# Deeper row ring for the expert FFN, double-buffered routing offsets with one scatter per step, and an earlier first block table

A Trainium2 kernel in raw Bass, reviewed for correctness before it was run.

## The reference

~~~python
import numpy as np
import jax
import jax.numpy as jnp
def _softmax(x, axis=-1):
    return jax.nn.softmax(x, axis=axis)
def _gelu(x):
    return jax.nn.gelu(x, approximate=True)
def _silu(x):
    return jax.nn.silu(x)
def _sigmoid(x):
    return jax.nn.sigmoid(x)
def _layernorm(x, axis=-1, eps=1e-05):
    m = jnp.mean(x, axis=axis, keepdims=True)
    v = jnp.var(x, axis=axis, keepdims=True)
    return (x - m) / jnp.sqrt(v + eps)
def _scatter_add(tgt, idx, src, axis=0):
    return tgt.at[idx].add(src)
def _segment_sum(src, seg, n):
    return jax.ops.segment_sum(src, seg, n)
kernel_name = 'mk_xattn_ffn_d1_seqx_r8_43a415'
def setup_inputs(seed: int=0):
    np.random.seed(seed)
    _w = jnp.asarray
    def _rec_inputs():
        import jax
        import jax.numpy as jnp
        _rk = jax.random.key(seed)
        x = -0.0002928 + 1 * jax.random.normal(jax.random.fold_in(_rk, 1), (128, 64, 128), jnp.float32)
        _lenS = 64 - jax.random.randint(jax.random.fold_in(_rk, 7), (128,), 0, max(1, 64 // 4) + 1, jnp.int32)
        _lenS2 = 64 - jax.random.randint(jax.random.fold_in(_rk, 8), (128,), 0, max(1, 64 // 4) + 1, jnp.int32)
        _ctx_1024P = jax.random.normal(jax.random.fold_in(_rk, 11), (128, 16, 128), jnp.float32)
        _ctx_1024c = jax.random.dirichlet(jax.random.fold_in(_rk, 511), 0.3 * jnp.ones((16,), jnp.float32), (128, 64))
        _ctx_1024t = jnp.einsum('bsk,bkd->bsd', _ctx_1024c, _ctx_1024P)
        _ctx_1024t = _ctx_1024t * jax.lax.rsqrt(jnp.mean(jnp.square(_ctx_1024t)) + 1e-12) * 0.953939
        ctx_1024 = -1.39393e-06 + 0.999914 * (_ctx_1024t + 0.3 * jax.random.normal(jax.random.fold_in(_rk, 611), (128, 64, 128), jnp.float32))
        return (x, ctx_1024)
    x, ctx_1024 = _rec_inputs()
    def _L0_xattn_setup():
        import jax, jax.numpy as jnp
        import numpy as np
        D_MODEL = 128
        NUM_HEADS = 16
        D_K = D_MODEL // NUM_HEADS
        def _split_heads(x, B, S):
            return x.reshape(B, S, NUM_HEADS, D_K).transpose(0, 2, 1, 3)
        key = jax.random.key(seed)
        ks = jax.random.split(key, 12)
        B, S, D = (2, 256, D_MODEL)
        s = 1.0 / np.sqrt(D)
        inp = {'Q': jax.random.normal(ks[0], (B, S, D), jnp.float32), 'K': jax.random.normal(ks[1], (B, S, D), jnp.float32), 'V': jax.random.normal(ks[2], (B, S, D), jnp.float32), 'Wq': jax.random.normal(ks[3], (D, D), jnp.float32) * s, 'bq': jax.random.normal(ks[4], (D,), jnp.float32) * s, 'Wk': jax.random.normal(ks[5], (D, D), jnp.float32) * s, 'bk': jax.random.normal(ks[6], (D,), jnp.float32) * s, 'Wv': jax.random.normal(ks[7], (D, D), jnp.float32) * s, 'bv': jax.random.normal(ks[8], (D,), jnp.float32) * s, 'Wo': jax.random.normal(ks[9], (D, D), jnp.float32) * s, 'bo': jax.random.normal(ks[10], (D,), jnp.float32) * s}
        return inp
    _L0_xattn_all = _L0_xattn_setup()
    _L0_xattn_in = {k: v for k, v in _L0_xattn_all.items() if k in ('Wq', 'bq', 'Wk', 'bk', 'Wv', 'bv', 'Wo', 'bo')}
    del _L0_xattn_all
    def _L0_ffn_setup():
        import jax, jax.numpy as jnp
        import numpy as np
        D_MODEL, D_FF, N_EXP = (128, 512, 8)
        key = jax.random.key(seed)
        ks = jax.random.split(key, 8)
        s = lambda fan_in: 1.0 / np.sqrt(fan_in)
        x = jax.random.normal(ks[0], (4, 256, D_MODEL), dtype=jnp.float32)
        Wr = jax.random.uniform(ks[1], (N_EXP, D_MODEL), jnp.float32, -s(D_MODEL), s(D_MODEL))
        br = jax.random.uniform(ks[2], (N_EXP,), jnp.float32, -s(D_MODEL), s(D_MODEL))
        W1 = jax.random.uniform(ks[3], (N_EXP, D_FF, D_MODEL), jnp.float32, -s(D_MODEL), s(D_MODEL))
        b1 = jax.random.uniform(ks[4], (N_EXP, D_FF), jnp.float32, -s(D_MODEL), s(D_MODEL))
        W2 = jax.random.uniform(ks[5], (N_EXP, D_MODEL, D_FF), jnp.float32, -s(D_FF), s(D_FF))
        b2 = jax.random.uniform(ks[6], (N_EXP, D_MODEL), jnp.float32, -s(D_FF), s(D_FF))
        return {'x': x, 'Wr': Wr, 'br': br, 'W1': W1, 'b1': b1, 'W2': W2, 'b2': b2}
    _L0_ffn_all = _L0_ffn_setup()
    _L0_ffn_in = {k: v for k, v in _L0_ffn_all.items() if k in ('Wr', 'br', 'W1', 'b1', 'W2', 'b2')}
    del _L0_ffn_all
    return {'x': x, 'ctx_1024': ctx_1024, 'L0_xattn_Wq': _L0_xattn_in['Wq'], 'L0_xattn_bq': _L0_xattn_in['bq'], 'L0_xattn_Wk': _L0_xattn_in['Wk'], 'L0_xattn_bk': _L0_xattn_in['bk'], 'L0_xattn_Wv': _L0_xattn_in['Wv'], 'L0_xattn_bv': _L0_xattn_in['bv'], 'L0_xattn_Wo': _L0_xattn_in['Wo'], 'L0_xattn_bo': _L0_xattn_in['bo'], 'L0_ffn_Wr': _L0_ffn_in['Wr'], 'L0_ffn_br': _L0_ffn_in['br'], 'L0_ffn_W1': _L0_ffn_in['W1'], 'L0_ffn_b1': _L0_ffn_in['b1'], 'L0_ffn_W2': _L0_ffn_in['W2'], 'L0_ffn_b2': _L0_ffn_in['b2']}
def reference(x, ctx_1024, L0_xattn_Wq, L0_xattn_bq, L0_xattn_Wk, L0_xattn_bk, L0_xattn_Wv, L0_xattn_bv, L0_xattn_Wo, L0_xattn_bo, L0_ffn_Wr, L0_ffn_br, L0_ffn_W1, L0_ffn_b1, L0_ffn_W2, L0_ffn_b2):
    import jax
    import jax.numpy as jnp
    def _L0_xattn_ref(Q, K, V, Wq, bq, Wk, bk, Wv, bv, Wo, bo):
        import jax, jax.numpy as jnp
        import numpy as np
        D_MODEL = 128
        NUM_HEADS = 16
        D_K = D_MODEL // NUM_HEADS
        def _split_heads(x, B, S):
            return x.reshape(B, S, NUM_HEADS, D_K).transpose(0, 2, 1, 3)
        B, S, D = Q.shape
        q = _split_heads(Q @ Wq.T + bq, B, S)
        k = _split_heads(K @ Wk.T + bk, B, S)
        v = _split_heads(V @ Wv.T + bv, B, S)
        scale = 1.0 / np.sqrt(D_K).astype(np.float32)
        scores = jnp.einsum('bhqd,bhkd->bhqk', q, k) * scale
        probs = jax.nn.softmax(scores, axis=-1)
        out = jnp.einsum('bhqk,bhkd->bhqd', probs, v)
        out = out.transpose(0, 2, 1, 3).reshape(B, S, D)
        return out @ Wo.T + bo
    def _L0_ffn_ref(x, Wr, br, W1, b1, W2, b2):
        import jax, jax.numpy as jnp
        import numpy as np
        D_MODEL, D_FF, N_EXP = (128, 512, 8)
        B, S, D = x.shape
        xf = x.reshape(-1, D)
        logits = xf @ Wr.T + br
        expert_idx = jnp.argmax(logits, axis=-1)
        h = jax.nn.relu(jnp.einsum('td,efd->etf', xf, W1) + b1[:, None, :])
        y = jnp.einsum('etf,edf->etd', h, W2) + b2[:, None, :]
        out = y[expert_idx, jnp.arange(xf.shape[0])]
        return out.reshape(B, S, D)
    x = x + _L0_xattn_ref(_layernorm(x, axis=-1), ctx_1024, ctx_1024, L0_xattn_Wq, L0_xattn_bq, L0_xattn_Wk, L0_xattn_bk, L0_xattn_Wv, L0_xattn_bv, L0_xattn_Wo, L0_xattn_bo)
    x = x + _L0_ffn_ref(_layernorm(x, axis=-1), L0_ffn_Wr, L0_ffn_br, L0_ffn_W1, L0_ffn_b1, L0_ffn_W2, L0_ffn_b2)
    return x
_drawn_inputs = setup_inputs
def setup_inputs(seed=0):
    import zlib
    import numpy as np
    out = dict(_drawn_inputs(seed))
    spreads = {}
    factors = {'L0_xattn_bk': 8.0, 'L0_ffn_b1': 3.258}
    for name, (base, spread) in spreads.items():
        noise = np.random.default_rng([zlib.crc32(name.encode()), seed]).standard_normal(out[name].shape)
        drawn = base * np.exp(spread * noise) if base else spread * noise
        out[name] = jnp.asarray(drawn.astype(out[name].dtype))
    for name, factor in factors.items():
        out[name] = (out[name] * factor).astype(out[name].dtype)
    return out
~~~

## The kernel before

This version passed the check below.

Parts that the change does not touch are left out, as marked.

~~~python
import concourse.bass as bass
from concourse import mybir
from contextlib import ExitStack
import numpy as np
P = 128
D = 128
SEQ = 64
BATCH = 128
TOK = BATCH * SEQ
NT = TOK // P
GT = 4
NG = NT // GT
GW = GT * P
H = 16
DK = D // H
HP = H // 2
E = 8
F = 512
FC = F // P
CAP = TOK + P
NB = TOK // P + E - 1
PADS = NB - TOK // P
ROWS = E * CAP + PADS * P
ST = 8
NS = NT // ST
RR = 8
ID, MU, RS = D, D + 1, D + 2
RW = D + 4
WEW = F + FC + D
EPS = 1e-5
SCALE = float(1.0 / np.sqrt(np.float32(DK)))
C_ID, C_TRI, C_ONE, C_OWN, C_DEN, C_SEL, C_PREF, C_BASE, C_LIM, C_BLK, C_EPS, C_1H, C_LE, C_END = np.cumsum(
    [0, P, P, P, 2 * DK, GT * 64, GT * P, E, E, NT, NB, 1, ST, E * E]).tolist()
(W_Q, W_K, W_V, W_BQ, W_BK, W_O, W_BV, W_BO, W_R, W_BR, W_END) = np.cumsum(
    [0, D, D, D, 1, 1, D, P, D, E, E]).tolist()
def constants():
    c = np.zeros((P, C_END), np.float32)
    p = np.arange(P)
    c[:, C_ID:C_ID + P] = np.eye(P)
    c[:, C_TRI:C_TRI + P] = p[:, None] < p[None, :]
    c[:, C_ONE:C_ONE + P] = 1
# ... lines 42 to 51 left out
    c[:, C_LIM:C_LIM + NT] = P * np.arange(NT)
    c[:, C_BLK:C_BLK + NB] = np.arange(NB)
    c[:, C_EPS] = EPS
    c[:, C_1H:C_1H + ST] = 1.5
# ... lines 56 to 60 left out
L_RD = 7
L_MUL = 8
L_X1 = 9
M_BN = L_X1 + 1
M_MOM = M_BN + ST - 1
M_SEED = 18
M_INV = (19, 20)
M_TR = L_X1 + 2
M_LG = M_TR + 1
M_TOP = 21
M_HOT = 22
M_RANK = 22
M_POS = 23
M_OUT = 23
INV_STEPS = 12
RK = 2 * P + 2 * ST * E
JS = 6
SOON = 2
STEPS = NT - ST + M_OUT - SOON + ST // 2
LAST = NT - ST + M_POS - SOON
F0 = NT + 3
J1 = 4
NB1 = (ST * (J1 + 1) * P - E * (P - 1)) // P
class Step:
    def __init__(self, it, r, ring):
        self.it, self.r, self.ring = it, r, ring
        self.n = it * ring + r
    def back(self, k):
        q, r = divmod(self.r - k, self.ring)
        return Step(self.it + q if q else self.it, r, self.ring)
    def turn(self, k):
        return self.it * (self.ring // k) + self.r // k + 1
    def batch(self, m):
# ... lines 94 to 96 left out
        return None if isinstance(j, int) and not 0 <= j < NS else j
    def routing(self, m):
        j = self.batch(m)
        if j is not None and j < JS:
# ... lines 101 to 103 left out
def need(eng, sem, value):
    if not isinstance(value, int) or value > 0:
        eng.wait_ge(sem, value)
def steps(eng, first, last, ring, body, peel=0, tail=0):
    lo = -(-max(first, peel) // ring)
    hi = (last - tail) // ring
    for n in range(first, lo * ring):
        body(Step(n // ring, n % ring, ring))
    if hi - lo > 1:
        with eng.Fori(lo, hi) as it:
            for r in range(ring):
                body(Step(it, r, ring))
    else:
        hi = lo
    for n in range(hi * ring, last):
        body(Step(n // ring, n % ring, ring))
def each_step(body):
    for n in range(STEPS):
        body(Step(n // ST, n % ST, ST))
def build(nc, x, ctxT, wts, we, w2, con, pad, ids, out):
    f32, i32 = mybir.dt.float32, mybir.dt.int32
    ALU, ACT, AX = mybir.AluOpType, mybir.ActivationFunctionType, mybir.AxisListType
    x_v = x.rearrange("(t p) d -> p t d", p=P)
    rows = nc.dram_tensor("rows", (ROWS, RW), f32).ap()
    ctx = ExitStack()
    with ctx:
        def sb(name, *shape, dt=f32):
            return ctx.enter_context(nc.sbuf_tensor(name, list(shape), dt))
        def sem(name):
            return ctx.enter_context(nc.semaphore(name))
        def sems(name, n):
            return [sem(f"{name}{i}") for i in range(n)]
        X = sb("X", P, NT, RW)
        BIG = sb("BIG", P, 3 * TOK)
        QT = BIG[:, 0:TOK]
        KT = BIG[:, TOK:2 * TOK]
        V = BIG[:, 2 * TOK:3 * TOK]
        C = sb("C", P, C_END)
        ident = C[:, C_ID:C_ID + P]
        W = sb("W", P, W_END)
        WQ, WK, WV, WO, BV = (W[:, a:a + D] for a in (W_Q, W_K, W_V, W_O, W_BV))
        BO = W[:, W_BO:W_BO + D]
        BQK = W[:, W_BQ:W_BQ + 2]
        WR, BR = W[:, W_R:W_R + E], W[:, W_BR:W_BR + E]
# ... lines 148 to 150 left out
        HALF, Y, YY = sb("HALF", P, ST), sb("Y", P, ST), sb("YY", P, ST)
        SD2 = sb("SD2", P, ST)
        LG, PREF = sb("LG", P, ST, E), sb("PREF", P, ST, E)
        TOP = sb("TOP", P, ST)
        HOT = sb("HOT", P, ST + 1, E, dt=mybir.dt.bfloat16)
        COUNT = sb("COUNT", P, 2, P, dt=mybir.dt.bfloat16)
        BASE = sb("BASE", P, E)
        BASE1 = sb("BASE1", 1, E)
        NB2 = NB - NB1
        CMP = W[0:1, W_Q:W_Q + E * max(NB1, NB2)]
        TB = W[0:1, W_BV:W_BV + 2 * NB2].rearrange("p (a n) -> p a n", a=2)
        TE = C[0:1, C_TRI:C_TRI + 10 * E].rearrange("p (a e) -> p a e", a=10)
        TI = C[0:1, C_ONE:C_ONE + 2 * E].rearrange("p (a e) -> p a e", a=2).bitcast(i32)
        TABI = sb("TABI", 1, 2, 2, NB, dt=i32)
        DONE = sb("DONE", 1, E + 1)
        POS = sb("POS", P, ST + 1, E)
        DEST = sb("DEST", P, ST)
        STAT, MS = sb("STAT", P, GT, 6), sb("MS", P, 4, GT)
        MV = sb("MV", P, 2, 2, GT)
        SD, RSTD = sb("SD", P, 2, GT), sb("RSTD", P, GT)
        KM = sb("KM", P, 2, HP, GW)
        SB = sb("SB", P, 3, H * SEQ)
        MX = sb("MX", P, 2, H)
        PT = sb("PT", P, 2, HP, P)
        XN = SB[:].rearrange("p r (t d) -> p (r t) d", d=D)[:, 0:2 * GT, :].rearrange("p (r t) d -> p r t d", r=2)
        XNT = SB[:, 1, :].rearrange("p (r w) -> p r w", r=2)
        CT = PT[:].rearrange("p r (k a) d -> p (r k) (a d)", k=2)
        VP = sb("VP", P, 2, 2, HP, 32)
        NUM = sb("NUM", P, 8, P)
        RD = sb("RD", P, 2, P)
        OT = sb("OT", P, 2, P)
# ... lines 182 to 186 left out
            if len(shape) == 3:
                v = v.rearrange("p (a b c) -> p a b c", a=shape[0], b=shape[1])
            return v, at + n
        at = TOK
        PADR, at = big(at, RW)
        WE, at = big(at, E, WEW)
        assert at <= 2 * TOK
        at = 0
        RT, at = big(at, RR, RW)
        RN, at = big(at, 4, P)
        XT, at = big(at, 2, P)
        km = KM[:].rearrange("p r h k -> p (r h k)")
        W2 = km[:, 0:E * F].rearrange("p (e c d) -> p e c d", e=E, c=FC)
        WS = km[:, E * F:E * F + 4 * WEW].rearrange("p (r f) -> p r f", r=4)
        HT = SB[:, 0, :].rearrange("p (r f) -> p r f", r=2)
        YO = SB[:, 1, :].rearrange("p (r d) -> p r d", r=RR)
        assert at <= TOK
        IDS = sb("IDS", P, NT, dt=i32)
        DESTI = sb("DESTI", P, ST, dt=i32)
        CNTI = sb("CNTI", 1, E, dt=i32)
        PS = ctx.enter_context(nc.psum_tensor("PS", [P, 8 * 512], f32))
        def bank(k, n=1):
            return PS[:, 512 * k:512 * (k + n)]
        con_in, w_in, ids_in, w2_in = sem("con_in"), sem("w_in"), sem("ids_in"), sem("w2_in")
        x_in, ct_in = sems("x_in", 4), sems("ct_in", 4)
        stat_done, mv_done, sd_done, rstd_done, xn_done = (sem(n) for n in ("stat_done", "mv_done", "sd_done", "rstd_done", "xn_done"))
        xt_done, xnt_ready = sem("xt_done"), sem("xnt_ready")
        q_done, k_done, v_done = sem("q_done"), sem("k_done"), sem("v_done")
        q_kept, k_kept, v_kept = sem("q_kept"), sem("k_kept"), sem("v_kept")
        bo_mm, bo_ready, xb_done = sem("bo_mm"), sem("bo_ready"), sem("xb_done")
        zeroed, vp_clear, warm, km_first = sem("zeroed"), sem("vp_clear"), sem("warm"), sem("km_first")
        km_in = sems("km_in", 2)
        vp_done = sem("vp_done")
        s_done, mx_done, sub_done, exp_done = (sem(n) for n in ("s_done", "mx_done", "sub_done", "exp_done"))
        pt_done, pt_ready, od_done, rd_done, ot_ready = (sem(n) for n in ("pt_done", "pt_ready", "od_done", "rd_done", "ot_ready"))
        wo_done, x1_done = sem("wo_done"), sem("x1_done")
        spread_go = sem("spread_go")
        half_done, gap_done, half2, gap2 = (sem(n) for n in ("half_done", "gap_done", "half2", "gap2"))
        stat2, mv2, inv_step, scaled = (sem(n) for n in ("stat2", "mv2", "inv_step", "scaled"))
        num_kept, rdx_done, wr_mm, wr_ready = (sem(n) for n in ("num_kept", "rdx_done", "wr_mm", "wr_ready"))
        seed_step, sd2_done, inv2_done = sem("seed_step"), sem("sd2_done"), sem("inv2_done")
        id_done, xt2_done, x1t_ready = (sem(n) for n in ("id_done", "xt2_done", "x1t_ready"))
        lgp_done, lg_ready, top_done, eq_done, pref_done, best_done, hot_done = (
            sem(n) for n in ("lgp_done", "lg_ready", "top_done", "eq_done", "pref_done", "best_done", "hot_done"))
        rank_done, zero_row, pos_done, posm_done, dest_done, desti_done = (
            sem(n) for n in ("rank_done", "zero_row", "pos_done", "posm_done", "dest_done", "desti_done"))
        base_carry = sem("base_carry")
        routed, sent = sems("routed", 4), sem("sent")
        padr_in, pads_out = sem("padr_in"), sem("pads_out")
        cnt_ready, tab_step, tab_ready, early = sem("cnt_ready"), sem("tab_step"), sem("tab_ready"), sem("early")
        rt_in, ws_ready, y_out = sems("rt_in", RR), sem("ws_ready"), sems("y_out", RR)
        we_in, rn_done = sem("we_in"), sem("rn_done")
        bx_done, bxt_ready, h_done, hb_done, h_ready = (sem(n) for n in ("bx_done", "bxt_ready", "h_done", "hb_done", "h_ready"))
        y_done, yx_done, yo_ready = sem("y_done"), sem("yx_done"), sem("yo_ready")
        block = ctx.enter_context(nc.Block())
        @block.sync
        def _(sp):
            def load_group(s):
                def go(before):
                    if before:
                        sp.wait_ge(stat_done, s.n - 3)
                    sp.dma_start(X[:, bass.ds(s.n * GT, GT), 0:D], x_v[:, bass.ds(s.n * GT, GT), :]).then_inc(x_in[s.r], 16)
                    if isinstance(s.n, int) and s.n == 0:
                        sp.dma_start(C[:], con).then_inc(con_in, 16)
                        sp.dma_start(W[:], wts).then_inc(w_in, 16)
                        sp.dma_start(IDS[:], ids).then_inc(ids_in, 16)
                    if before:
                        sp.wait_ge(v_done, s.n - 3)
                        sp.wait_ge(k_done, s.n - 3)
                    sp.dma_start(CT[:, s.r, :], ctxT[:, bass.ds(s.n * GW, GW)]).then_inc(ct_in[s.r], 16)
                go(not isinstance(s.n, int) or s.n >= 4)
            steps(sp, 0, NG, 4, load_group, peel=4)
            sp.wait_ge(zeroed, 8)
            def spread(s):
# ... lines 261 to 263 left out
                sp.sem_inc(spread_go, 1)
                at = bass.ds(s.n * GW, GW)
                for g in range(2):
                    for j in range(HP):
                        own = slice(SEQ * g + DK * j, SEQ * g + DK * (j + 1))
                        sp.dma_start(KM[own, s.r, j, :], KT[own, at]).then_inc(km_in[s.r], 16)
            steps(sp, 1, NG, 2, spread, peel=2)
            for r in range(2):
                sp.wait_ge(km_in[r], 16 * H * (NG // 2 - 1 + r))
            sp.dma_start(PADR[:], pad).then_inc(padr_in, 16)
            sp.dma_start(WE[:], we).then_inc(we_in, 16)
            sp.wait_ge(s_done, NT - GT)
            sp.dma_start(W2, w2).then_inc(w2_in, 16)
            sp.wait_ge(padr_in, 16)
            for k in range(PADS):
                sp.dma_start(rows[E * CAP + k * P:E * CAP + (k + 1) * P, :], PADR[:]).then_inc(pads_out, 16)
            def load_block(part):
                def load(s):
                    whole = not isinstance(s.n, int)
                    if whole or s.n < NB:
                        row = sp.value_load(TABI[0:1, part, 0, bass.ds(s.n, 1)], min_val=0, max_val=ROWS - P)
                        need(sp, y_out[s.r], 16 * s.it)
                        sp.dma_start(RT[:, s.r, :], rows[bass.ds(row, P), :]).then_inc(rt_in[s.r], 16)
                return load
            sp.wait_ge(tab_ready, 1)
            sp.wait_ge(s_done, NT)
            for q in range(4):
                sp.wait_ge(routed[q], 16 * ST // 4 * (J1 + 1))
            steps(sp, 0, 3 * RR, RR, load_block(0), peel=RR)
            sp.wait_ge(cnt_ready, 1)
            for e in range(E):
                load_block(0)(Step(3, e, RR))
                end = sp.value_load(CNTI[0:1, e:e + 1], min_val=0, max_val=ROWS - P)
                sp.dma_start(rows[bass.ds(end, P), :], PADR[:]).then_inc(pads_out, 16)
            sp.wait_ge(tab_ready, 2)
            sp.wait_ge(pads_out, 16 * (PADS + E))
            for q in range(4):
                sp.wait_ge(routed[q], 16 * NT // 4)
            steps(sp, NB1, NB, RR, load_block(1), peel=NB1 + RR)
        @block.gpsimd
        def _(pool):
            pool.wait_ge(ids_in, 16)
            nc.gpsimd.tensor_copy(X[:, :, ID:ID + 1].bitcast(i32), IDS[:].unsqueeze(2)).then_inc(id_done, 1)
            nc.gpsimd.memset(X[:, :, RS + 1:RW], 0.0).then_inc(id_done, 1)
            pool.wait_ge(bo_ready, 1)
            clear = KM[:].rearrange("p r h k -> p (r h k)").rearrange("p (c w) -> p c w", c=8)
            def stage1(n):
                pool.wait_ge(xn_done, n + 1)
                g = X[:, n * GT:(n + 1) * GT, 0:D]
                nc.gpsimd.tensor_tensor(g, g, BO.unsqueeze(1).to_broadcast([P, GT, D]), ALU.add).then_inc(xb_done, 1)
                if n < 8:
                    nc.gpsimd.memset(clear[:, n, :], 0.0).then_inc(zeroed, 1)
                if n == 8:
                    nc.gpsimd.memset(VP[:], 0.0).then_inc(vp_clear, 1)
                    pool.wait_ge(zeroed, 4)
                    pool.wait_ge(k_kept, 1)
                if 8 <= n < 12:
                    for k in range(4 * (n - 8), 4 * (n - 7)):
                        g, j = divmod(k, HP)
                        own = slice(SEQ * g + DK * j, SEQ * g + DK * (j + 1))
                        pool.dma_start(KM[own, 0, j, :], KT[own, 0:GW]).then_inc(km_first, 16)
            for n in range(NG):
                stage1(n)
            pool.wait_ge(v_kept, NG)
            pool.wait_ge(vp_clear, 1)
            pool.wait_ge(id_done, 2)
            last_row, last_token = pool.to_reg(ROWS - 1), pool.to_reg(TOK - 1)
            def newton(j, first, last):
                for k in range(first, last):
                    turn, part = divmod(k, 4)
                    if part == 0:
                        op = nc.gpsimd.tensor_tensor(YY[:], Y[:], Y[:], ALU.mult)
                    elif part == 1:
                        op = nc.gpsimd.tensor_tensor(YY[:], YY[:], HALF[:], ALU.mult)
                    elif part == 2:
                        op = nc.gpsimd.tensor_tensor(YY[:], C[:, C_1H:C_1H + ST], YY[:], ALU.subtract)
                    else:
                        end = Y[:] if turn < INV_STEPS // 4 - 1 else X[:, bass.ds(j * ST, ST), RS]
                        op = nc.gpsimd.tensor_tensor(end, YY[:], Y[:], ALU.mult)
                    op.then_inc(inv_step, 1)
                    pool.wait_ge(inv_step, INV_STEPS * j + k + 1)
            def masks(s):
                j = s.batch(M_INV[0])
                if j is not None and j < JS:
                    pool.wait_ge(seed_step, 4 * j + 4)
                    newton(j, 0, 6)
                j = s.batch(M_INV[1])
                if j is not None and j < JS:
                    newton(j, 6, INV_STEPS)
                t = s.n - 1
                if 0 <= t < NT:
                    need(pool, od_done, t - 1)
                    for z in range(2):
                        dst = VP[:, t % 2].rearrange("p b (c z) m -> p (b c) z m", z=2)[:, :, z, 16 * z:16 * z + 16].rearrange("p g (r w) -> p g r w", w=DK)
                        v = V[:, bass.ds(t * P, P)].rearrange("p (g z w) -> p g z w", z=2, w=DK)[:, :, z, :].unsqueeze(2).to_broadcast([P, 8, 2, DK])
                        own = C[:, C_OWN:C_OWN + 2 * DK].rearrange("p (r w) -> p r w", w=DK).unsqueeze(1).to_broadcast([P, 8, 2, DK])
                        last = nc.gpsimd.tensor_tensor(dst, v, own, ALU.mult)
                    last.then_inc(vp_done, 1)
                j = s.routing(M_OUT)
                if j is not None:
                    pool.wait_ge(dest_done, j + 1)
                    for q in range(4):
                        need(pool, routed[q], 16 * (ST // 4) * j)
                    pool.sem_inc(sent, 1)
                    nc.gpsimd.tensor_copy(DESTI[:], DEST[:]).then_inc(desti_done, 1)
                    pool.wait_ge(desti_done, j + 1)
                    pool.sem_inc(sent, 1)
                for t in range(ST):
                    j = s.routing(M_OUT + t // 2)
                    if j is not None:
                        pool.sem_inc(sent, 1)
                        nc.gpsimd.indirect_dma_start(
                            out=rows, out_offset=bass.IndirectOffsetOnAxis(ap=DESTI[:, t:t + 1], axis=0),
                            in_=X[:, j * ST + t, :], in_offset=None,
                            bounds_check=last_row, oob_is_err=False).then_inc(routed[t % 4], 16)
            def home(s):
                pool.wait_ge(yo_ready, s.n + 1)
                pool.sem_inc(sent, 1)
                nc.gpsimd.indirect_dma_start(
                    out=out, out_offset=bass.IndirectOffsetOnAxis(ap=RT[:, s.r, ID:ID + 1].bitcast(i32), axis=0),
                    in_=YO[:, s.r, :], in_offset=None, bounds_check=last_token, oob_is_err=False).then_inc(y_out[s.r], 16)
            for n in range(STEPS):
                masks(Step(n // ST, n % ST, ST))
                if n >= F0 + 3:
                    k = n - F0 - 3
                    home(Step(k // RR, k % RR, RR))
            steps(pool, STEPS - F0 - 3, NB, RR, home)
            for r in range(RR):
                pool.wait_ge(y_out[r], 16 * len(range(r, NB, RR)))
        @block.scalar
        def _(act):
            act.wait_ge(warm, 1)
            nc.scalar.activation(MX[:, 0, 0:1], MX[:, 1, 0:1], ACT.Sqrt)
            act.wait_ge(con_in, 16)
            def root(n, dst, src, slots, mv, sd, rstd):
                need(act, rstd, n + 1 - slots)
                act.wait_ge(mv, n + 1)
                nc.scalar.activation(dst, src, ACT.Sqrt, bias=C[:, C_EPS:C_EPS + 1]).then_inc(sd, 1)
            def keep(t):
                whole = not isinstance(t.n, int)
                if whole or t.n < NG:
                    root(t.n, SD[:, t.r, :], MV[:, t.r, 1, :], 2, mv_done, sd_done, rstd_done)
# ... lines 406 to 415 left out
                act.wait_ge(k_done, s.n + 1)
                nc.scalar.activation(KT[:, bass.ds(s.n * GW, GW)], bank(4 + s.r), ACT.Identity, bias=BQK[:, 1:2]).then_inc(k_kept, 1)
                act.wait_ge(v_done, s.n + 1)
                nc.scalar.copy(V[:, bass.ds(s.n * GW, GW)], bank(6 + s.r)).then_inc(v_kept, 1)
                act.wait_ge(q_done, s.n + 1)
                nc.scalar.activation(QT[:, bass.ds(s.n * GW, GW)], bank(2 + s.r), ACT.Identity, bias=BQK[:, 0:1]).then_inc(q_kept, 1)
            steps(act, 0, NG + 1, 2, keep, peel=4, tail=2)
            def softmax(s):
                n = s.n
# ... lines 425 to 445 left out
                if n < NT:
                    act.wait_ge(sub_done, n + 1)
                    nc.scalar.activation(SB[:, n % 3, :], SB[:, n % 3, :], ACT.Exp, scale=SCALE).then_inc(exp_done, 1)
            def ffn(part):
                def stage(s):
                    whole = not isinstance(s.n, int)
                    if whole or 1 <= s.n < NB + 1:
                        b = s.back(1)
                        act.wait_ge(bx_done, b.n + 1)
                        need(act, h_done, b.n - 1)
                        nc.scalar.copy(XT[:, b.r % 2, :], bank(b.r % 2)[:, 0:P]).then_inc(bxt_ready, 1)
                    if whole or s.n < NB:
                        need(act, h_done, s.n - 3)
                        need(act, yx_done, s.n - 3)
                        ex = act.value_load(TABI[0:1, part, 1, bass.ds(s.n, 1)], min_val=0, max_val=E - 1)
                        nc.scalar.copy(WS[:, s.r % 4, :], WE[:, bass.ds(ex, 1), :].rearrange("p e f -> p (e f)")).then_inc(ws_ready, 1)
                    if whole or s.n >= 2:
                        b = s.back(2)
                        act.wait_ge(hb_done, b.n + 1)
                        nc.scalar.activation(HT[:, b.r % 2, :], HT[:, b.r % 2, :], ACT.Relu).then_inc(h_ready, 1)
                return stage
            for n in range(F0):
                softmax(Step(n // ST, n % ST, ST))
            act.wait_ge(we_in, 16)
            act.wait_ge(s_done, NT)
            act.wait_ge(tab_ready, 1)
            for n in range(F0, STEPS):
                k = n - F0
                ffn(0)(Step(k // RR, k % RR, RR))
                softmax(Step(n // ST, n % ST, ST))
            steps(act, STEPS - F0, NB1, RR, ffn(0))
            act.wait_ge(tab_ready, 2)
            steps(act, NB1, NB + 2, RR, ffn(1), tail=2)
        @block.vector
        def _(dve):
# ... lines 481 to 530 left out
            def stage3_early(s):
                j = s.routing(M_TOP)
                if j is not None:
# ... lines 534 to 542 left out
                    nc.vector.tensor_tensor(PREF[:], bank(7)[:, 2 * P + ST * E * (j % 2):2 * P + ST * E * (j % 2 + 1)].rearrange("p (t e) -> p t e", e=E),
                                            X[:, bass.ds(j * ST, ST), RS:RS + 1].to_broadcast([P, ST, E]), ALU.mult).then_inc(scaled, 1)
                    dve.wait_ge(scaled, j + 1)
                    nc.vector.tensor_tensor(LG[:], PREF[:], BR.unsqueeze(1).to_broadcast([P, ST, E]), ALU.add).then_inc(lg_ready, 1)
                    dve.wait_ge(lg_ready, j + 1)
                    nc.vector.tensor_reduce(TOP[:], LG[:], axis=AX.X, op=ALU.max).then_inc(top_done, 1)
                    dve.wait_ge(top_done, j + 1)
                    nc.vector.tensor_tensor(PREF[:], LG[:], TOP[:].unsqueeze(2).to_broadcast([P, ST, E]), ALU.is_ge).then_inc(eq_done, 1)
                j = s.routing(M_HOT)
                if j is not None:
                    dve.wait_ge(eq_done, j + 1)
                    nc.vector.tensor_tensor(LG[:], PREF[:], C[:, C_PREF:C_PREF + E].unsqueeze(1).to_broadcast([P, ST, E]), ALU.mult).then_inc(pref_done, 1)
                    dve.wait_ge(pref_done, j + 1)
                    nc.vector.tensor_reduce(TOP[:], LG[:], axis=AX.X, op=ALU.max).then_inc(best_done, 1)
                    dve.wait_ge(best_done, j + 1)
                    need(dve, rank_done, j)
# ... lines 559 to 561 left out
                if j is not None:
# ... lines 563 to 569 left out
                    nc.vector.tensor_copy(BASE[:], POS[:, ST, :]).then_inc(base_carry, 1)
                    if j == J1:
                        nc.vector.tensor_copy(BASE1[:], POS[0:1, ST, :]).then_inc(early, 1)
                    nc.vector.tensor_tensor(LG[:], POS[:, 0:ST, :], HOT[:, 0:ST, :], ALU.mult).then_inc(posm_done, 1)
                    dve.wait_ge(posm_done, j + 1)
                    need(dve, desti_done, j)
                    nc.vector.tensor_reduce(DEST[:], LG[:], axis=AX.X, op=ALU.add).then_inc(dest_done, 1)
            def stage2(s):
                n = s.n
                stage3_early(s)
                sc = bank(2 * (n % 2), 2).rearrange("p (h k) -> p h k", h=H)
                if n < NT:
                    dve.wait_ge(s_done, n + 1)
                    nc.vector.tensor_reduce(MX[:, n % 2, :], sc, axis=AX.X, op=ALU.max).then_inc(mx_done, 1)
                g, late = divmod(n - L_RD, GT)
                if late == 0 and 0 <= g < NG:
                    dve.wait_ge(od_done, GT * g + GT)
                    nc.vector.reciprocal(RD[:, g % 2, :], bank(5)[:, P * (g % 2):P * (g % 2) + P]).then_inc(rd_done, 1)
                if n < NT:
                    dve.wait_ge(mx_done, n + 1)
                    need(dve, pt_done, 2 * (n - 2))
                    nc.vector.tensor_tensor(SB[:, n % 3].rearrange("p (h k) -> p h k", h=H), sc,
                                            MX[:, n % 2, :].unsqueeze(2).to_broadcast([P, H, SEQ]), ALU.subtract).then_inc(sub_done, 1)
                need(dve, rdx_done, min(n - L_MUL + 1, NT))
                need(dve, wo_done, min(n - L_X1 + 1, NT))
                for i in range(4):
                    j = s.batch(M_LG + 2 * i)
                    if j is not None:
                        dve.wait_ge(lgp_done, 4 * j + i + 1)
                j = s.routing(M_RANK)
                if j is not None:
                    dve.wait_ge(rank_done, j + 1)
# ... lines 602 to 609 left out
            def stage3_late(s):
                for t in range(ST):
                    j = s.batch(M_BN + t)
                    if j is not None:
                        if isinstance(s.n, int):
                            dve.wait_ge(x1_done, j * ST + t + 1)
                        x1 = X[:, bass.ds(j * ST + t, 1), 0:D].rearrange("p a d -> p (a d)")
                        nc.vector.bn_stats(STAT2[:, t, :], x1).then_inc(stat2, 1)
                j = s.batch(M_MOM)
                if j is not None:
                    dve.wait_ge(stat2, ST * j + ST)
                    moments(j, STAT2, MS2, X[:, bass.ds(j * ST, ST), MU], VAR2[:], half2, gap2, mv2, (inv_step, INV_STEPS * j) if j <= JS else (sd2_done, j - JS))
                j = s.batch(M_SEED)
                if j is not None and j < JS:
                    dve.wait_ge(mv2, j + 1)
                    nc.vector.tensor_scalar(VAR2[:], VAR2[:], EPS, None, ALU.add).then_inc(seed_step, 1)
                    dve.wait_ge(seed_step, 4 * j + 1)
                    nc.vector.tensor_scalar(YY[:].bitcast(i32), VAR2[:].bitcast(i32), 1, None, ALU.logical_shift_right).then_inc(seed_step, 1)
                    dve.wait_ge(seed_step, 4 * j + 2)
                    nc.vector.tensor_scalar(Y[:].bitcast(i32), YY[:].bitcast(i32), -1.0, float(0x5f3759df), ALU.mult, ALU.add).then_inc(seed_step, 1)
                    dve.wait_ge(seed_step, 4 * j + 3)
                    nc.vector.tensor_scalar(HALF[:], VAR2[:], 0.5, None, ALU.mult).then_inc(seed_step, 1)
# ... lines 632 to 637 left out
            def row(k):
                return TE[0:1, k, :]
            FULL, UPTO, GAIN, LEFT, NEXT, ALL, REM, UPTO2, GAIN2, FIRST = range(10)
            first = C[0:1, C_BASE:C_BASE + E]
            upper = C[0:1, C_LE:C_LE + E * E].rearrange("p (a b) -> p a b", a=E)
            square = CMP[0:1, 0:E * E].rearrange("p (a b) -> p a b", a=E)
            def blocks_of(dst, base, more):
                link(nc.vector.scalar_tensor_tensor(TI[:, 0, :], base, more, first, ALU.add, ALU.subtract))
                link(nc.vector.tensor_scalar(TI[:, 1, :], TI[:, 0, :], 7, None, ALU.logical_shift_right))
                link(nc.vector.tensor_copy(row(dst), TI[:, 1, :]))
            def running_sum(dst, src):
                link(nc.vector.tensor_tensor(square, row(src).unsqueeze(1).to_broadcast([1, E, E]), upper, ALU.mult))
                link(nc.vector.tensor_reduce(row(dst), square, axis=AX.X, op=ALU.add))
            def passed(n, upto):
                past = CMP[0:1, 0:n * E].rearrange("p (i e) -> p i e", e=E)
                link(nc.vector.tensor_tensor(past, C[0:1, C_BLK:C_BLK + n].unsqueeze(2).to_broadcast([1, n, E]),
                                             row(upto).unsqueeze(1).to_broadcast([1, n, E]), ALU.is_ge))
                link(nc.vector.tensor_reduce(TB[0:1, 0, 0:n], past, axis=AX.X, op=ALU.add))
            def starts(n, gain):
                past = CMP[0:1, 0:n * E].rearrange("p (i e) -> p i e", e=E)
                link(nc.vector.tensor_tensor(past, past, row(gain).unsqueeze(1).to_broadcast([1, n, E]), ALU.mult))
                link(nc.vector.tensor_reduce(TB[0:1, 1, 0:n], past, axis=AX.X, op=ALU.add))
            def table(n):
                if n == NT - 6:
                    dve.wait_ge(early, 1)
                    blocks_of(FULL, BASE1[:], 0.0)
                if n == NT - 5:
                    running_sum(UPTO, FULL)
                if n == NT - 3:
                    passed(NB1, UPTO)
                if n == NT - 2:
                    link(nc.vector.tensor_scalar(TABI[:, 0, 1, 0:NB1], TB[0:1, 0, 0:NB1], float(E - 1), None, ALU.min))
                    link(nc.vector.tensor_scalar(row(GAIN), row(FULL), -float(P), float(CAP), ALU.mult, ALU.add))
                if n == NT:
                    starts(NB1, GAIN)
                    nc.vector.tensor_tensor(TABI[:, 0, 0, 0:NB1], TB[0:1, 1, 0:NB1], C[0:1, C_LIM:C_LIM + NB1], ALU.add).then_inc(tab_ready, 1)
                if n == NT + 5:
                    link(nc.vector.tensor_tensor(row(LEFT), row(FULL), row(UPTO), ALU.subtract))
                    link(nc.vector.tensor_scalar(row(LEFT), row(LEFT), float(NB1), 0.0, ALU.add, ALU.max))
                if n == NT + 6:
                    link(nc.vector.memset(DONE[:], 0.0))
                    link(nc.vector.tensor_tensor(DONE[:, 0:E], row(LEFT), row(FULL), ALU.min))
                    link(nc.vector.tensor_scalar(row(NEXT), DONE[:, 1:E + 1], float(P), float(CAP), ALU.mult, ALU.add))
                if n == LAST:
                    dve.wait_ge(base_carry, NS + 1)
                    nc.vector.tensor_copy(CNTI[:], BASE[0:1, :]).then_inc(cnt_ready, 1)
                    blocks_of(ALL, BASE[0:1, :], float(P - 1))
                if n == LAST + 1:
                    link(nc.vector.tensor_tensor(row(REM), row(ALL), DONE[:, 0:E], ALU.subtract))
                    running_sum(UPTO2, REM)
                    link(nc.vector.scalar_tensor_tensor(row(GAIN2), row(ALL), -float(P), row(NEXT), ALU.mult, ALU.add))
                if n == LAST + 2:
                    passed(NB - NB1, UPTO2)
                    link(nc.vector.tensor_scalar(TABI[:, 1, 1, NB1:NB], TB[0:1, 0, 0:NB - NB1], float(E - 1), None, ALU.min))
                if n == LAST + 3:
                    starts(NB - NB1, GAIN2)
                    link(nc.vector.scalar_tensor_tensor(TB[0:1, 0, 0:NB - NB1], DONE[:, 0:1].to_broadcast([1, NB - NB1]), float(P),
                                                        TB[0:1, 1, 0:NB - NB1], ALU.mult, ALU.add))
                    nc.vector.tensor_tensor(TABI[:, 1, 0, NB1:NB], TB[0:1, 0, 0:NB - NB1], C[0:1, C_LIM:C_LIM + NB - NB1], ALU.add).then_inc(tab_ready, 1)
            def ffn(s):
                whole = not isinstance(s.n, int)
                if whole or s.n < NB:
                    need(dve, bx_done, s.n - 3)
                    dve.wait_ge(rt_in[s.r], 16 * (s.it + 1))
                    nc.vector.tensor_scalar(RN[:, s.r % 4, :], RT[:, s.r, 0:D], RT[:, s.r, MU:MU + 1], RT[:, s.r, RS:RS + 1],
                                            ALU.subtract, ALU.mult).then_inc(rn_done, 1)
                if whole or 2 <= s.n < NB + 2:
                    b = s.back(2)
                    dve.wait_ge(h_done, b.n + 1)
# ... lines 707 to 711 left out
                if whole or s.n >= 3:
                    b = s.back(3)
                    need(dve, y_out[b.r], 16 * b.it)
                    dve.wait_ge(y_done, b.n + 1)
                    nc.vector.tensor_tensor(YO[:, b.r, :], bank(4 + b.r % 2)[:, 0:D],
                                            WS[:, b.r % 4, F + FC:WEW], ALU.add).then_inc(yx_done, 1)
                    dve.wait_ge(yx_done, b.n + 1)
                    nc.vector.tensor_tensor(YO[:, b.r, :], YO[:, b.r, :], RT[:, b.r, 0:D], ALU.add).then_inc(yo_ready, 1)
            dve.wait_ge(xb_done, NG)
            for n in range(F0):
                stage2(Step(n // ST, n % ST, ST))
                table(n)
            dve.wait_ge(pt_done, 2 * NT)
            dve.wait_ge(vp_done, NT)
            for n in range(F0, STEPS):
                k = n - F0
                ffn(Step(k // RR, k % RR, RR))
                stage2(Step(n // ST, n % ST, ST))
                table(n)
            steps(dve, STEPS - F0, NB + 3, RR, ffn, tail=3)
        @block.tensor
        def _(pe):
# ... lines 734 to 915 left out
def kernel(x, ctx_1024, L0_xattn_Wq, L0_xattn_bq, L0_xattn_Wk, L0_xattn_bk, L0_xattn_Wv, L0_xattn_bv,
# ... lines 917 to 938 left out
    args = [nc.dram_tensor("in_" + k, a.shape, mybir.dt.from_np(a.dtype), kind="ExternalInput").ap()
            for k, a in arrays.items()]
    out = nc.dram_tensor("out", (TOK, D), mybir.dt.float32, kind="ExternalOutput").ap()
# ... lines 942 to 945 left out
~~~

## The change

The change lets the expert FFN run further ahead by raising the block ring `RR` from 8 to 16 slots for `RT`, `YO`, `rt_in` and `y_out`. It issues the routing scatters one per step instead of two, spreading each batch over eight steps. `DESTI` gets two halves and `routed` two sets of semaphores, so a batch can start while the previous one is still being sent. The first block table is built two steps earlier, so that the block loads can start once the scores are done.

~~~diff
--- before.py
+++ after.py
@@ -22,9 +22,9 @@
 PADS = NB - TOK // P
 ROWS = E * CAP + PADS * P
 ST = 8
 NS = NT // ST
-RR = 8
+RR = 16
 ID, MU, RS = D, D + 1, D + 2
 RW = D + 4
 WEW = F + FC + D
 EPS = 1e-5
@@ -198,12 +198,12 @@
         km = KM[:].rearrange("p r h k -> p (r h k)")
         W2 = km[:, 0:E * F].rearrange("p (e c d) -> p e c d", e=E, c=FC)
         WS = km[:, E * F:E * F + 4 * WEW].rearrange("p (r f) -> p r f", r=4)
         HT = SB[:, 0, :].rearrange("p (r f) -> p r f", r=2)
-        YO = SB[:, 1, :].rearrange("p (r d) -> p r d", r=RR)
+        YO = SB[:, 1:3, :].rearrange("p s (r d) -> p (s r) d", d=D)
         assert at <= TOK
         IDS = sb("IDS", P, NT, dt=i32)
-        DESTI = sb("DESTI", P, ST, dt=i32)
+        DESTI = sb("DESTI", P, 2, ST, dt=i32)
         CNTI = sb("CNTI", 1, E, dt=i32)
         PS = ctx.enter_context(nc.psum_tensor("PS", [P, 8 * 512], f32))
         def bank(k, n=1):
             return PS[:, 512 * k:512 * (k + n)]
@@ -230,9 +230,9 @@
             sem(n) for n in ("lgp_done", "lg_ready", "top_done", "eq_done", "pref_done", "best_done", "hot_done"))
         rank_done, zero_row, pos_done, posm_done, dest_done, desti_done = (
             sem(n) for n in ("rank_done", "zero_row", "pos_done", "posm_done", "dest_done", "desti_done"))
         base_carry = sem("base_carry")
-        routed, sent = sems("routed", 4), sem("sent")
+        routed, sent = sems("routed", 8), sem("sent")
         padr_in, pads_out = sem("padr_in"), sem("pads_out")
         cnt_ready, tab_step, tab_ready, early = sem("cnt_ready"), sem("tab_step"), sem("tab_ready"), sem("early")
         rt_in, ws_ready, y_out = sems("rt_in", RR), sem("ws_ready"), sems("y_out", RR)
         we_in, rn_done = sem("we_in"), sem("rn_done")
@@ -286,20 +286,22 @@
                         sp.dma_start(RT[:, s.r, :], rows[bass.ds(row, P), :]).then_inc(rt_in[s.r], 16)
                 return load
             sp.wait_ge(tab_ready, 1)
             sp.wait_ge(s_done, NT)
-            for q in range(4):
-                sp.wait_ge(routed[q], 16 * ST // 4 * (J1 + 1))
-            steps(sp, 0, 3 * RR, RR, load_block(0), peel=RR)
+            for q in range(8):
+                sp.wait_ge(routed[q], 16 * ST // 4 * ((J1 + 2 - q // 4) // 2))
+            for n in range(NB1 - E):
+                load_block(0)(Step(n // RR, n % RR, RR))
             sp.wait_ge(cnt_ready, 1)
             for e in range(E):
-                load_block(0)(Step(3, e, RR))
+                n = NB1 - E + e
+                load_block(0)(Step(n // RR, n % RR, RR))
                 end = sp.value_load(CNTI[0:1, e:e + 1], min_val=0, max_val=ROWS - P)
                 sp.dma_start(rows[bass.ds(end, P), :], PADR[:]).then_inc(pads_out, 16)
             sp.wait_ge(tab_ready, 2)
             sp.wait_ge(pads_out, 16 * (PADS + E))
-            for q in range(4):
-                sp.wait_ge(routed[q], 16 * NT // 4)
+            for q in range(8):
+                sp.wait_ge(routed[q], 16 * NT // 8)
             steps(sp, NB1, NB, RR, load_block(1), peel=NB1 + RR)
         @block.gpsimd
         def _(pool):
             pool.wait_ge(ids_in, 16)
@@ -362,33 +364,33 @@
                 j = s.routing(M_OUT)
                 if j is not None:
                     pool.wait_ge(dest_done, j + 1)
                     for q in range(4):
-                        need(pool, routed[q], 16 * (ST // 4) * j)
+                        need(pool, routed[4 * (j % 2) + q], 16 * (ST // 4) * (j // 2))
                     pool.sem_inc(sent, 1)
-                    nc.gpsimd.tensor_copy(DESTI[:], DEST[:]).then_inc(desti_done, 1)
+                    nc.gpsimd.tensor_copy(DESTI[:, j % 2, :], DEST[:]).then_inc(desti_done, 1)
                     pool.wait_ge(desti_done, j + 1)
                     pool.sem_inc(sent, 1)
                 for t in range(ST):
-                    j = s.routing(M_OUT + t // 2)
+                    j = s.routing(M_OUT + t)
                     if j is not None:
                         pool.sem_inc(sent, 1)
                         nc.gpsimd.indirect_dma_start(
-                            out=rows, out_offset=bass.IndirectOffsetOnAxis(ap=DESTI[:, t:t + 1], axis=0),
+                            out=rows, out_offset=bass.IndirectOffsetOnAxis(ap=DESTI[:, j % 2, t:t + 1], axis=0),
                             in_=X[:, j * ST + t, :], in_offset=None,
-                            bounds_check=last_row, oob_is_err=False).then_inc(routed[t % 4], 16)
+                            bounds_check=last_row, oob_is_err=False).then_inc(routed[4 * (j % 2) + t % 4], 16)
             def home(s):
                 pool.wait_ge(yo_ready, s.n + 1)
                 pool.sem_inc(sent, 1)
                 nc.gpsimd.indirect_dma_start(
                     out=out, out_offset=bass.IndirectOffsetOnAxis(ap=RT[:, s.r, ID:ID + 1].bitcast(i32), axis=0),
                     in_=YO[:, s.r, :], in_offset=None, bounds_check=last_token, oob_is_err=False).then_inc(y_out[s.r], 16)
-            for n in range(STEPS):
+            for n in range(STEPS + ST // 2):
                 masks(Step(n // ST, n % ST, ST))
                 if n >= F0 + 3:
                     k = n - F0 - 3
                     home(Step(k // RR, k % RR, RR))
-            steps(pool, STEPS - F0 - 3, NB, RR, home)
+            steps(pool, STEPS + ST // 2 - F0 - 3, NB, RR, home)
             for r in range(RR):
                 pool.wait_ge(y_out[r], 16 * len(range(r, NB, RR)))
         @block.scalar
         def _(act):
@@ -657,19 +659,19 @@
                 past = CMP[0:1, 0:n * E].rearrange("p (i e) -> p i e", e=E)
                 link(nc.vector.tensor_tensor(past, past, row(gain).unsqueeze(1).to_broadcast([1, n, E]), ALU.mult))
                 link(nc.vector.tensor_reduce(TB[0:1, 1, 0:n], past, axis=AX.X, op=ALU.add))
             def table(n):
-                if n == NT - 6:
+                if n == NT - 8:
                     dve.wait_ge(early, 1)
                     blocks_of(FULL, BASE1[:], 0.0)
+                if n == NT - 7:
+                    running_sum(UPTO, FULL)
                 if n == NT - 5:
-                    running_sum(UPTO, FULL)
-                if n == NT - 3:
                     passed(NB1, UPTO)
-                if n == NT - 2:
+                if n == NT - 4:
                     link(nc.vector.tensor_scalar(TABI[:, 0, 1, 0:NB1], TB[0:1, 0, 0:NB1], float(E - 1), None, ALU.min))
                     link(nc.vector.tensor_scalar(row(GAIN), row(FULL), -float(P), float(CAP), ALU.mult, ALU.add))
-                if n == NT:
+                if n == NT - 2:
                     starts(NB1, GAIN)
                     nc.vector.tensor_tensor(TABI[:, 0, 0, 0:NB1], TB[0:1, 1, 0:NB1], C[0:1, C_LIM:C_LIM + NB1], ALU.add).then_inc(tab_ready, 1)
                 if n == NT + 5:
                     link(nc.vector.tensor_tensor(row(LEFT), row(FULL), row(UPTO), ALU.subtract))
~~~

## The check

The check is the build for the chip, then a run in the instruction-level simulator with its race detector on. The run must end, and the outputs must be finite and agree with the reference within bounds. The ways it can end:

A. it passes
B. a data race: two accesses to the same memory (SBUF, PSUM or DRAM) that nothing orders, a PSUM bank conflict among them
C. a semaphore race: a wait that different increments can meet, or an increment or clear that is not ordered with a wait and can change what the wait sees
D. deadlock or hang: instructions wait on each other for ever, whether the build finds the cycle, the simulator stops, or the run times out
E. NaN or inf turns up in an output or on the way
F. wrong values: finite, but they differ from the reference by more than the check allows
G. a read of memory that was never written or still holds another tile's data, or an access out of bounds
H. the build refuses the kernel: no space, an operand or instruction that the hardware rules do not allow, or a check of the builder such as low-precision accumulation
I. the chip stops the program with an error

## The review, before the run

Constants: NT=64, NB=71, NB1=32, STEPS=81, F0=67, LAST=77, J1=4, JS=6. The bodies of `batch` and `routing` are partly hidden. They are read as batch j at step 8j+m, and two steps sooner for j>=6. STEPS and LAST agree with that.

**Routing offsets.** Batch 5 writes `DESTI` at step 63 and sends over 63..70. Batch 6 writes at 69 and sends over 69..76, so the two overlap at steps 69 and 70. They use halves 1 and 0, so batch 5's last offsets survive.

Batch j rewrites its half after `need(pool, routed[4 * (j % 2) + q], 16 * (ST // 4) * (j // 2))`. Each batch puts two DMAs, 32 counts, on each of its four semaphores, and j//2 earlier batches share the parity. For j=6 that is 96 (batches 0, 2, 4). For j=7 it is 96 (batches 1, 3, 5), whose last send is at step 70, before the write at 77. `DEST` itself is still guarded by `desti_done`.

**Waits on `routed` in sync.** For batches 0..4 the first wait is 32*3=96 for q<4 and 32*2=64 for q>=4. Batch 6 may add to the even set only after pool has seen 96, and batch 5 to the odd set only after 64. No later increment can stand in for a missing one. The final wait is 16*64//8=128, which is four batches of 32.

**Step counts in pool.** Batch 7 sends over 77..84, and `range(STEPS + ST // 2)` reaches 84. `home` covers k=0..14 there, and `steps(pool, 15, NB, ...)` covers n=15, a loop over 16..63, then 64..70. No block is lost or repeated. In steps 81..84 the other `masks` conditions yield nothing.

**Deadlock.** The last send comes after `home(13)`, which needs vector FFN stage 16 and so load 16. Load 16 needs only `y_out[0]`, that is `home(0)`. Loads 24..31 need homes 8..15. None of these waits for the second table or the full `routed` count. `cnt_ready` and `tab_ready` 2 come from vector steps 77 and 80, which need only FFN blocks up to 13, and loads 0..15 need no `y_out`.

**Sync loads.** `range(NB1 - E)` gives 0..23 and the pad loop gives 24..31 with `n // RR` equal to 1. The last `steps` gives 32..70, all unrolled because only one full turn remains.

**Aliases.** `RT`, `RN` and `XT` end at column 2880 of the old QT area, below TOK. Loads wait `s_done` NT first. `YO` becomes `SB` slots 1 and 2, where the two dims merge into 16 rows of 128. Slot 2 is last used by tile 62, and vector waits `pt_done` 2*NT before any FFN write. Reuse of a `YO` or `RT` slot still waits on `y_out` for block n-16.

**Earlier table.** `BASE1` is written at step 8*4+23=55, and `early` is awaited at 56. The spacing between table parts is unchanged. The scratch rows over `C_TRI`, `C_ONE` and `W` were already overwritten from 58 on while later batches were still being ranked, so no recurring reader uses them. A hidden one-off reader at 56 or 57 is unlikely.

**Loops.** The vector FFN loop now starts at `it`=1, so `16 * b.it` is 0 at run time for r<3. That wait passes at once and is right, since block 13 is the first user of its slot. The scalar second part still loops over 32..63.

**Resources.** Visible semaphores go from 117 to 137. `DESTI` adds 32 bytes. Sync now unrolls 79 `value_load` calls against 55, which matters only if registers are never reused.

Numerics are untouched. Least trust: register pressure from the unrolled loads and the 16-wide loop bodies, then the hidden tensor-engine FFN loop under the new `RR`.

Chances: A 82, B 4, C 3, D 3, E 0.5, F 1.5, G 1, H 4.5, I 0.5.

Forecast: A.

## The result

The version passed the check. It also gave the right result on a Trainium2 chip.

## An earlier try

An earlier version of this change failed with a semaphore race:

~~~text
SemaphoreRace: Pool (I-1939) waits for semaphore $179 routed0 >= 32, which can be met by Pool (I-1801) (incremented it to 16), Pool (I-1834) (incremented it to 32) and also by Pool (I-1871) (incremented it to 48), Pool (I-1904) (incremented it to 64): on hardware the wait may pass after either.
~~~

From that version to this one:

~~~diff
--- before.py
+++ after.py
@@ -225,19 +225,19 @@
         stat2, mv2, inv_step, scaled = (sem(n) for n in ("stat2", "mv2", "inv_step", "scaled"))
         num_kept, rdx_done, wr_mm, wr_ready = (sem(n) for n in ("num_kept", "rdx_done", "wr_mm", "wr_ready"))
         seed_step, sd2_done, inv2_done = sem("seed_step"), sem("sd2_done"), sem("inv2_done")
         id_done, xt2_done, x1t_ready = (sem(n) for n in ("id_done", "xt2_done", "x1t_ready"))
         lgp_done, lg_ready, top_done, eq_done, pref_done, best_done, hot_done = (
             sem(n) for n in ("lgp_done", "lg_ready", "top_done", "eq_done", "pref_done", "best_done", "hot_done"))
         rank_done, zero_row, pos_done, posm_done, dest_done, desti_done = (
             sem(n) for n in ("rank_done", "zero_row", "pos_done", "posm_done", "dest_done", "desti_done"))
         base_carry = sem("base_carry")
-        routed, sent = sems("routed", 4), sem("sent")
+        routed, sent = sems("routed", 8), sem("sent")
         padr_in, pads_out = sem("padr_in"), sem("pads_out")
         cnt_ready, tab_step, tab_ready, early = sem("cnt_ready"), sem("tab_step"), sem("tab_ready"), sem("early")
         rt_in, ws_ready, y_out = sems("rt_in", RR), sem("ws_ready"), sems("y_out", RR)
         we_in, rn_done = sem("we_in"), sem("rn_done")
         bx_done, bxt_ready, h_done, hb_done, h_ready = (sem(n) for n in ("bx_done", "bxt_ready", "h_done", "hb_done", "h_ready"))
         y_done, yx_done, yo_ready = sem("y_done"), sem("yx_done"), sem("yo_ready")
         block = ctx.enter_context(nc.Block())
         @block.sync
         def _(sp):
@@ -281,32 +281,32 @@
                 def load(s):
                     whole = not isinstance(s.n, int)
                     if whole or s.n < NB:
                         row = sp.value_load(TABI[0:1, part, 0, bass.ds(s.n, 1)], min_val=0, max_val=ROWS - P)
                         need(sp, y_out[s.r], 16 * s.it)
                         sp.dma_start(RT[:, s.r, :], rows[bass.ds(row, P), :]).then_inc(rt_in[s.r], 16)
                 return load
             sp.wait_ge(tab_ready, 1)
             sp.wait_ge(s_done, NT)
-            for q in range(4):
-                sp.wait_ge(routed[q], 16 * ST // 4 * (J1 + 1))
+            for q in range(8):
+                sp.wait_ge(routed[q], 16 * ST // 4 * ((J1 + 2 - q // 4) // 2))
             for n in range(NB1 - E):
                 load_block(0)(Step(n // RR, n % RR, RR))
             sp.wait_ge(cnt_ready, 1)
             for e in range(E):
                 n = NB1 - E + e
                 load_block(0)(Step(n // RR, n % RR, RR))
                 end = sp.value_load(CNTI[0:1, e:e + 1], min_val=0, max_val=ROWS - P)
                 sp.dma_start(rows[bass.ds(end, P), :], PADR[:]).then_inc(pads_out, 16)
             sp.wait_ge(tab_ready, 2)
             sp.wait_ge(pads_out, 16 * (PADS + E))
-            for q in range(4):
-                sp.wait_ge(routed[q], 16 * NT // 4)
+            for q in range(8):
+                sp.wait_ge(routed[q], 16 * NT // 8)
             steps(sp, NB1, NB, RR, load_block(1), peel=NB1 + RR)
         @block.gpsimd
         def _(pool):
             pool.wait_ge(ids_in, 16)
             nc.gpsimd.tensor_copy(X[:, :, ID:ID + 1].bitcast(i32), IDS[:].unsqueeze(2)).then_inc(id_done, 1)
             nc.gpsimd.memset(X[:, :, RS + 1:RW], 0.0).then_inc(id_done, 1)
             pool.wait_ge(bo_ready, 1)
             clear = KM[:].rearrange("p r h k -> p (r h k)").rearrange("p (c w) -> p c w", c=8)
             def stage1(n):
@@ -359,31 +359,31 @@
                         dst = VP[:, t % 2].rearrange("p b (c z) m -> p (b c) z m", z=2)[:, :, z, 16 * z:16 * z + 16].rearrange("p g (r w) -> p g r w", w=DK)
                         v = V[:, bass.ds(t * P, P)].rearrange("p (g z w) -> p g z w", z=2, w=DK)[:, :, z, :].unsqueeze(2).to_broadcast([P, 8, 2, DK])
                         own = C[:, C_OWN:C_OWN + 2 * DK].rearrange("p (r w) -> p r w", w=DK).unsqueeze(1).to_broadcast([P, 8, 2, DK])
                         last = nc.gpsimd.tensor_tensor(dst, v, own, ALU.mult)
                     last.then_inc(vp_done, 1)
                 j = s.routing(M_OUT)
                 if j is not None:
                     pool.wait_ge(dest_done, j + 1)
                     for q in range(4):
-                        need(pool, routed[q], 16 * (ST // 4) * (j - 1))
+                        need(pool, routed[4 * (j % 2) + q], 16 * (ST // 4) * (j // 2))
                     pool.sem_inc(sent, 1)
                     nc.gpsimd.tensor_copy(DESTI[:, j % 2, :], DEST[:]).then_inc(desti_done, 1)
                     pool.wait_ge(desti_done, j + 1)
                     pool.sem_inc(sent, 1)
                 for t in range(ST):
                     j = s.routing(M_OUT + t)
                     if j is not None:
                         pool.sem_inc(sent, 1)
                         nc.gpsimd.indirect_dma_start(
                             out=rows, out_offset=bass.IndirectOffsetOnAxis(ap=DESTI[:, j % 2, t:t + 1], axis=0),
                             in_=X[:, j * ST + t, :], in_offset=None,
-                            bounds_check=last_row, oob_is_err=False).then_inc(routed[t % 4], 16)
+                            bounds_check=last_row, oob_is_err=False).then_inc(routed[4 * (j % 2) + t % 4], 16)
             def home(s):
                 pool.wait_ge(yo_ready, s.n + 1)
                 pool.sem_inc(sent, 1)
                 nc.gpsimd.indirect_dma_start(
                     out=out, out_offset=bass.IndirectOffsetOnAxis(ap=RT[:, s.r, ID:ID + 1].bitcast(i32), axis=0),
                     in_=YO[:, s.r, :], in_offset=None, bounds_check=last_token, oob_is_err=False).then_inc(y_out[s.r], 16)
             for n in range(STEPS + ST // 2):
                 masks(Step(n // ST, n % ST, ST))
                 if n >= F0 + 3:
~~~

## Which parts matter

Each of these was run through the same check:

- the change without its part at lines 202 to 234 (from `YO = SB[:, 1, :].rearrange("p (r d) -> p r d", r=RR)`) of the kernel before: was refused by the build ("IndexError: list index out of range /   line 944, in kernel: build(nc, *args, out) /   line 242, in build: @block.sync")
- the change without its part at lines 290 to 301 (from `for q in range(4):`) of the kernel before: deadlocked ("DeadlockException: Deadlock detected! / simulate(): machine quiescent with 6 timeline(s) still parked — deadlock: /   core 0 I-10843: parked on SemWait { wait: SyncWait { sync_type: semaphore, id: 154, ant_name: Some("scaled"), wait_mode: sem_ge_imm, wait_value: Some(7), wait_reg: None }, receive_overhead_ns: 12 }")
- the change without its part at lines 366 to 372 (from `need(pool, routed[q], 16 * (ST // 4) * j)`) of the kernel before: was refused by the build ("AssertionError: tensor_copy free size mismatch: AP[0] has 16 elements per partition, AP[1] has 8 elements per partition /   line 944, in kernel: build(nc, *args, out) /   line 305, in build: @block.gpsimd")

## Why

**Scatter counts.** Batch j+1 may now be issued while batch j is still in flight, so a count must show which batch has landed. The earlier try had the two `DESTI` halves but one set of four semaphores, with `need(pool, routed[q], 16 * (ST // 4) * (j - 1))`. At j=2 that asks for 32. Batch 0 raises `routed0` to 16 and 32, and batch 1, already issued, to 48 and 64. The tool reported exactly this: `waits for semaphore $179 routed0 >= 32`, which four increments could meet.

Now batch j increments only `routed[4 * (j % 2) + t % 4]`. When pool waits for `16 * (ST // 4) * (j // 2)`, the increments issued so far on that set come from the j//2 earlier batches of the same parity, and the wait asks for all of them. At j=2 the even set has carried 32 and the wait is 32. The half it guards, `DESTI[:, j % 2, :]`, was last read by those same batches.

**Sync waits.** The first wait covers batches 0..4: 96 on the even set and 64 on the odd set. Batch 6 cannot add to the even set until pool has seen 96, nor batch 5 to the odd set until 64, so neither can stand in. By the same arithmetic, the earlier try's 160 on a shared semaphore could have mixed batches 4 and 5, since batch 5 needed only 128. The tool did not report that wait.

With the sync part left at its old form, the run deadlocked. In code order, sync reaches a wait for 16\*2\*5=160 on `routed[0]`, which can collect only 4\*32=128, before its first block load. Vector at step 67 runs `ffn` for block 0 ahead of `stage2`, and waits on `rt_in[0]` for that load. The `scaled` increment of batch 6 lies in that same `stage2`, if the hidden `routing` puts it at 48+21-2=67. The timeline shown is parked on `scaled` at 7. The message does not name its engine.

**Declarations.** Without the part at 202 to 234 the build stopped in the sync block with a list index out of range, since the loops over eight met four semaphores. Without the pool part at 366 to 372 it refused the copy, 16 elements against 8. Both runs stop early, so they show that the parts belong together and nothing about ordering.

**`YO`.** Sixteen rows of 128 need 2048 columns, which is `SB` slots 1 and 2. Slot 2 last held softmax tile 62. Vector executes `dve.wait_ge(pt_done, 2 * NT)` before its first FFN write. Reuse inside the ring is held by `need(dve, y_out[b.r], 16 * b.it)` and by the load's wait on `y_out`. Keeping `SB[:, 1, :]` with `r=RR` would have given rows of 64 (not run past the index error).

**Tail of the sends.** Batch 7 sends over steps 77..84, and `range(STEPS + ST // 2)` reaches 84. Stopping at 80 would leave the odd set at 112 against sync's final 128, a hang by the counts (not run).

**Earlier table.** `BASE1` is copied at step 55 and `early` is awaited at 56, on the same engine. Moving that wait before step 55 would make vector wait for its own later increment (not run).

The evidence does not isolate the ring depth, the earlier table or the longer pool loop. The passing run covers them only together, and parts of the step schedule and all of the tensor engine's code are left out above.

## On a chip

The version also gave the right result on a Trainium2 chip, so its values are not left open, though that result does not prove every ordering. The Trainium skill's page "DMA: Bandwidth & Descriptors" says that two DMAs in flight on one semaphore can let a partial wait pass before the first has landed; by the code, each wait on `routed` asks for every increment that can be issued to that set before the awaited value is reached. Whether the deeper ring saves time rests on nothing shown.

## The review in hindsight

The review was right, and the step that decided it was the count on `routed`: "No later increment can stand in for a missing one." It reached that by showing that batch 6 needs 96 and batch 5 needs 64 before either may add. This is the property whose absence made the earlier try fail.

Its deadlock walk also holds: the last send follows `home(13)`, which needs no load later than 16, and of the homes load 16 waits only for `home(0)`. Its count of 79 unrolled `value_load` calls in sync against 55 (16 of those 55 in loop bodies) checks out, and the build accepted them.

One place was left to likelihood: "A hidden one-off reader at 56 or 57 is unlikely." The lines that would settle it are left out above, and the passing run closed it. The review spent its least-trust remark on registers and the hidden tensor loop. The earlier try shows that the semaphore counts were the fragile place, and the review had worked those out with numbers.

## What to carry to other kernels

When a buffer gains a second half so that two batches of DMAs can be in flight, check whether the completion semaphores need a second set as well. A wait for all but the newest batch on a shared semaphore can be met by the newest batch, if that batch can be issued before the older ones have been waited for. At each wait on a semaphore that DMAs raise, list every increment that can be issued before the awaited value is reached and check that the value needs all of them. Then recompute every other wait on the same semaphores: here the old value of 160 against a new total of 128 deadlocked the kernel.
